# A change to a kernel

A Trainium2 kernel in raw Bass. Each change is traced through the code before it is run; then its result is given, and at the end why.

## The inputs

From the reference program:

~~~python
kernel_name = 'mk_gnn_preln_d2_gnn_r32_f59db1'
~~~

The reference program's inputs, by name, type and shape:

~~~text
x: float32 [3125, 48]
src: int32 [103125]
dst: int32 [103125]
edge_attr_48: float32 [103125, 48]
L0_gnn_eps: float32 [1]
L1_gnn_theta_w: float32 [48, 48]
L1_gnn_theta_b: float32 [48]
L1_gnn_phi_w: float32 [48, 48]
L1_gnn_phi_b: float32 [48]
~~~

## The kernel

This version passes the check below. Parts that the changes do not touch are left out, as marked.

~~~python
from contextlib import ExitStack
import concourse.bass as bass
from concourse import mybir
P = 128
ALU = mybir.AluOpType
ACT = mybir.ActivationFunctionType
F32 = mybir.dt.float32
F16 = mybir.dt.float16
BF16 = mybir.dt.bfloat16
I32 = mybir.dt.int32
AX_X = mybir.AxisListType.X
BIG = 3.0e38
LN_EPS = 1e-5
def gnn_two_layer_kernel(nc, x, src, src_cols, dst, edge_attr, eps, theta_t, theta_b, phi_t, phi_b, out):
    N, D = x.shape
    E = src.shape[0]
    COLS = -(-E // P)
    LAST = E - (P - 1) * COLS
    T = 31
    CHUNKS = COLS // T
    PAIRS = CHUNKS // 2
    A = -(-N // P)
    NT = N - (A - 1) * P
    FULL = (LAST // T) // 2
    assert COLS == CHUNKS * T and CHUNKS == 2 * PAIRS and FULL == PAIRS - 1 and 0 < LAST < COLS
    PB = 8
    TBL = 4
    Q = ((12, 12), (12, 12))
    G = tuple(tuple(T - q for q in pair) for pair in Q)
    QMAX = max(q for pair in Q for q in pair)
    SPLITS = 3
    H = -(-A // 2)
    BANK = 4
    BANKS = 3
    def odd_rows(q):
        return q // (q & -q)
    assert all(odd_rows(q) > 1 for pair in Q for q in pair) and QMAX <= BANK * BANKS and H * P <= 2048
    GROUPS = [(0, 5), (5, 9), (9, H)]
    NG = len(GROUPS)
    HALF = COLS // 2
    A2 = 2 * H
    assert A <= CHUNKS <= A2
    WHOLE = A // PB * PB
    NODES = [(a, a + PB) for a in range(0, WHOLE - PB, PB)]
    NODES += [(a, min(a + TBL, A)) for a in range(WHOLE - PB, A, TBL)]
    table_d = [nc.dram_tensor(f"table{L}_d", (A * P, D), F32) for L in range(2)]
    key_d = nc.dram_tensor("key_d", (COLS * P,), F16)
    scan_d = [nc.dram_tensor(f"scan{L}_d", (P * COLS, D), F32) for L in range(2)]
    with ExitStack() as ctx:
        def sb(name, shape, dt=F32):
            return ctx.enter_context(nc.sbuf_tensor(name, shape, dt))
        def psum(name, shape):
            return ctx.enter_context(nc.psum_tensor(name, shape, F32))
        def sem(name):
            return ctx.enter_context(nc.semaphore(name))
        dst_i = sb("dst_i", [P, COLS], I32)
        src_i = sb("src_i", [P, COLS], I32)
        same = sb("same", [P, COLS])
        penalty = sb("penalty", [P, COLS])
        dst_lo = sb("dst_lo", [P, COLS], BF16)
        dst_hi = sb("dst_hi", [P, COLS], BF16)
        mask = sb("mask", [P, COLS, 2], BF16)
        idx = [sb(f"idx{s}", [P, T], I32) for s in range(2)]
        gat = [sb(f"gat{s}", [P, G[0][s], D]) for s in range(2)]
        attr = [sb(f"attr{s}", [P, T, D]) for s in range(2)]
        msg = sb("msg", [P, D, T + 1])
        keep = sb("keep", [P, D, T + 1])
        state = [sb(f"state{s}", [P, D, T + 1]) for s in range(2)]
# ... lines 69 to 72 left out
        parts = sb("parts", [P, H, SPLITS, 2 * D], BF16)
        picked = sb("picked", [P, QMAX, 2, D])
        xin = sb("xin", [P, A, D])
        cen = sb("cen", [P, 2 * H, D])
        hid = sb("hid", [P, 2 * H, D])
        val = sb("val", [P, A, D])
        atab = sb("atab", [P, 2 * H, D])
        nstat = sb("nstat", [P, 4, A])
        hT = [sb(f"hT{g}", [65, PB * P]) for g in range(2)]
        wcat = sb("wcat", [65, 2 * D])
        eps_t = sb("eps_t", [P, 1])
        rowsel = sb("rowsel", [P, A2 * P], BF16)
        fixsel = sb("fixsel", [P, A2 * P])
        iota_f = sb("iota_f", [P, P])
        pidx = sb("pidx", [P, 1])
        ident = sb("ident", [P, P])
        shift = sb("shift", [P, P])
        wrap = sb("wrap", [P, P])
        pidx_b = sb("pidx_b", [P, 1], BF16)
        negj = sb("negj", [P, 1])
        node = sb("node", [P, A2])
        signs = sb("signs", [P, 2, A2])
        signed = sb("signed", [P, HALF], BF16)
        rowno = sb("rowno", [P, A2])
        last = sb("last", [P, 1])
        cum = sb("cum", [P, A])
        scratch = sb("scratch", [P, A])
# ... lines 100 to 104 left out
        through = [sb(f"through{L}", [P, D]) for L in range(2)]
# ... lines 106 to 110 left out
        fixpen = sb("fixpen", [P, A])
        banks = psum("banks", [P, 8, 512])
        ps_gat = [banks[:, BANKS * s:BANKS * (s + 1), :] for s in range(2)]
        ps_row, ps_small = banks[:, 6, :], banks[:, 7, :]
        ps_fix, ps_hT, ps_tab = banks[:, 0:4, :], banks[:, 4:6, :], banks[:, 6:8, :]
        edges_in = sem("edges_in")
        x_in = sem("x_in")
        cols_in = sem("cols_in")
        key_out = sem("key_out")
        key_in = [[sem(f"key_in{L}{s}") for s in range(2)] for L in range(2)]
        small_in = sem("small_in")
        w_in = sem("w_in")
        attr_in = [sem(f"attr_in{s}") for s in range(2)]
        table_out = [sem(f"table_out{L}") for L in range(2)]
        gathered = [[sem(f"gathered{L}{s}") for s in range(2)] for L in range(2)]
        stored = [[sem(f"stored{L}{s}") for s in range(2)] for L in range(2)]
        ends_in = [[sem(f"ends_in{L}{g}") for g in range(len(NODES))] for L in range(2)]
        out_done = sem("out_done")
        pads_set = sem("pads_set")
# ... lines 130 to 133 left out
        consts_ready = sem("consts_ready")
        var_ready = sem("var_ready")
        std_ready = sem("std_ready")
        table_ready = [sem(f"table_ready{L}") for L in range(2)]
        idx_ready = [sem(f"idx_ready{L}") for L in range(2)]
        summed = [sem(f"summed{L}") for L in range(2)]
        keys_made = sem("keys_made")
        key_ready = [sem(f"key_ready{L}") for L in range(2)]
        onehot_ready = [sem(f"onehot_ready{L}") for L in range(2)]
        groups_done = [sem(f"groups_done{L}") for L in range(2)]
        psum_read = [sem(f"psum_read{L}") for L in range(2)]
        half_summed = sem("half_summed")
        part_cast = [sem(f"part_cast{L}") for L in range(2)]
        rest_ready = [sem(f"rest_ready{L}") for L in range(2)]
        rowsel_ready = sem("rowsel_ready")
        row_mm = sem("row_mm")
        row_read = sem("row_read")
        cum_ready = sem("cum_ready")
        msg_ready = [sem(f"msg_ready{L}") for L in range(2)]
# ... lines 153 to 163 left out
        hid_ready = sem("hid_ready")
        hT_mm = sem("hT_mm")
        hT_copied = sem("hT_copied")
        tab_mm = sem("tab_mm")
        tab_copied = sem("tab_copied")
        out_ready = sem("out_ready")
        chunk_begun = sem("chunk_begun")
        dve_step = sem("dve_step")
        block = ctx.enter_context(nc.Block())
        dst_rows = dst[0:(P - 1) * COLS].rearrange("(p t) -> p t", p=P - 1)
        attr_head = edge_attr[0:(P - 1) * COLS, :].rearrange("(p t) f -> p (t f)", p=P - 1)
        attr_full = bass.AP(edge_attr.tensor, 0, [[COLS * D, P], [1, LAST * D]])
        def full_cols(v):
            return bass.AP(v.tensor, 0, [[COLS, P], [1, LAST]])
        def scan_rows(L):
            return scan_d[L].ap().rearrange("(p t) f -> p (t f)", p=P)
        def node_rows(v):
            return v[0:(A - 1) * P, :].rearrange("(a b) f -> b a f", b=P)
        def key_view(L, s):
            rows_ = odd_rows(Q[L][s])
            w = Q[L][s] * P // rows_
            return keyb[s][:, 0:rows_ * (w + 2)].rearrange("p (r c) -> p r c", c=w + 2)[:, :, 0:w]
        def pair_view(tile, a, b):
            return tile[:, a:b + b % 2, :].rearrange("p (h z) f -> p h (z f)", z=2)
        @block.sync
        def _(sp):
            sp.dma_start(xin[:, 0:A - 1, :], node_rows(x)).then_inc(x_in, 16)
            sp.wait_ge(pads_set, 1)
            sp.dma_start(xin[0:NT, A - 1, :], x[(A - 1) * P:N, :]).then_inc(x_in, 16)
            sp.dma_start(rows[0][:].rearrange("p t f -> p (t f)").bitcast(I32)[:, 0:COLS],
                         src_cols.rearrange("c p -> (c p)").rearrange("(q c) -> q c", q=P)).then_inc(cols_in, 16)
            for tile, v in ((src_i, src), (dst_i, dst)):
                head = v[0:(P - 1) * COLS].rearrange("(p t) -> p t", p=P - 1)
                sp.dma_start(tile[:, 0:LAST], full_cols(v)).then_inc(edges_in, 16)
                sp.dma_start(tile[0:P - 1, LAST:COLS], head[:, LAST:COLS]).then_inc(edges_in, 16)
                if tile is src_i:
                    sp.wait_ge(keys_made, 1)
                    sp.dma_start(key_d.ap().rearrange("(q c) -> q c", q=P),
                                 rows[1][:].rearrange("p t f -> p (t f)").bitcast(F16)[:, 0:COLS]).then_inc(key_out, 16)
            def load_key(L, k, s):
                n = Q[L][s] * P
                sp.dma_start(keyraw[s][:, 0:n], key_d.ap()[bass.ds((k * T + G[L][s]) * P, n)].unsqueeze(0).to_broadcast([P, n])
                             ).then_inc(key_in[L][s], 16)
# ... lines 207 to 225 left out
            def store_chunk(L, i, s):
                sp.wait_ge(unpacked[L], 2 * i + s + 1)
                sp.dma_start(scan_rows(L)[:, bass.ds((2 * i + s) * T * D, T * D)],
                             rows[s][:].rearrange("p t f -> p (t f)")).then_inc(stored[L][s], 16)
            def store_table(L, tile, a, b, n):
                sp.wait_ge(table_ready[L], n)
                sp.dma_start(table_d[L].ap().rearrange("(a b) f -> b a f", b=P)[:, a:b, :], tile[:, a:b, :]).then_inc(table_out[L], 16)
            def next_key(L, i, s):
                sp.wait_ge(key_ready[L], 2 * i + s + 1)
                load_key(L, 2 * i + s + 2, s)
            store_table(0, hid, 0, A, 1)
            with sp.Fori(0, FULL - 1) as i:
                for s in range(2):
                    next_key(0, i, s)
                    sp.wait_ge(msg_ready[0], 2 * i + s + 1)
                    sp.dma_start(attr[s][:].rearrange("p t f -> p (t f)"),
                                 attr_full[:, bass.ds((2 * (i + 1) + s) * T * D, T * D)]).then_inc(attr_in[s], 16)
# ... lines 243 to 266 left out
            for g, (a, b) in enumerate(NODES):
                sp.wait_ge(out_ready, g + 1)
                if a < A - 1:
                    e = min(b, A - 1)
                    sp.dma_start(node_rows(out)[:, a:e, :], val[:, a:e, :]).then_inc(out_done, 16)
                if b == A:
                    sp.dma_start(out[(A - 1) * P:N, :], val[0:NT, A - 1, :]).then_inc(out_done, 16)
            sp.wait_ge(out_done, 16 * (sum(a < A - 1 for a, _ in NODES) + 1))
        @block.gpsimd
        def _(pool):
            nc.gpsimd.iota(pidx[:], [[0, 1]], base=0, channel_multiplier=1, allow_small_or_imprecise_dtypes=True)
            nc.gpsimd.iota(iota_f[:], [[1, P]], base=0, channel_multiplier=0, allow_small_or_imprecise_dtypes=True)
            nc.gpsimd.iota(node[:], [[P, A2]], base=0, channel_multiplier=1, allow_small_or_imprecise_dtypes=True
                           ).then_inc(iota_done, 1)
            nc.gpsimd.iota(fixsel[:], [[1, A2 * P]], base=0, channel_multiplier=0, allow_small_or_imprecise_dtypes=True
                           ).then_inc(numbers_done, 1)
            def gather_chunk(L, i, s):
                pool.wait_ge(idx_ready[L], 2 * i + s + 1)
                pool.sem_inc(chunk_begun, 1)
                to = gat[s] if L == 0 else attr[s]
                for t in range(G[L][s]):
                    nc.gpsimd.indirect_dma_start(
                        out=to[:, t, :], out_offset=None, in_=table_d[L].ap(),
                        in_offset=bass.IndirectOffsetOnAxis(ap=idx[s][:, t:t + 1], axis=0),
                    ).then_inc(gathered[L][s], 16)
            for L in range(2):
                pool.wait_ge(table_out[L], 16 * (1 if L == 0 else len(NODES)))
                with pool.Fori(0, PAIRS) as i:
                    for s in range(2):
                        gather_chunk(L, i, s)
                for s in range(2):
                    pool.wait_ge(stored[L][s], 16 * PAIRS)
                pool.wait_ge(end_ready, 1)
                if L == 1:
                    pool.wait_ge(hid_ready, len(NODES))
                for g, (a0, a1) in enumerate(NODES):
                    for a in range(a0, a1):
                        nc.gpsimd.indirect_dma_start(
                            out=val[:, a, :], out_offset=None, in_=scan_d[L].ap(),
                            in_offset=bass.IndirectOffsetOnAxis(ap=end_i[:, a:a + 1], axis=0),
                        ).then_inc(ends_in[L][g], 16)
        @block.scalar
        def _(act):
            def load_idx(L, i, s):
                nc.scalar.copy(idx[s][:, 0:G[L][s]], src_i[:, bass.ds((2 * i + s) * T, G[L][s])]).then_inc(idx_ready[L], 1)
            def rebase_key(L, i, s):
                act.wait_ge(key_in[L][s], 16 * (i + 1))
                nc.scalar.activation(key_view(L, s), keyraw[s][:, 0:Q[L][s] * P].rearrange("p (r c) -> p r c", r=odd_rows(Q[L][s])),
                                     ACT.Identity, bias=negj[:]).then_inc(key_ready[L], 1)
            def root(n, a, b):
                act.wait_ge(var_ready, n)
                nc.scalar.activation(nstat[:, 3, a:b], nstat[:, 2, a:b], ACT.Sqrt).then_inc(std_ready, 1)
            def cast_part(L, g, n, tile, a, b):
                if n:
                    act.wait_ge(rest_ready[L], (SPLITS - 1) * g + n)
                nc.scalar.copy(parts[:, a // 2:-(-b // 2), n, :], pair_view(tile if n == 0 else atab, a, b)).then_inc(part_cast[L], 1)
            def count_row(k, half):
                act.wait_ge(row_mm, 2 * k + half + 1)
                if half == 0:
                    nc.scalar.copy(rowno[:, bass.ds(k, 1)], ps_row[:, HALF:HALF + 1])
                act.wait_ge(row_read, 2 * k + half + 1)
                nc.scalar.activation(signed[:], ps_row[:, 0:HALF], ACT.Sign, bias=node[:, bass.ds(k, 1)], scale=-1.0,
                                     accum_out=signs[:, half, bass.ds(k, 1)]).then_inc(row_read, 1)
            act.sem_inc(row_read, 1)
            act.wait_ge(edges_in, 64)
            for s in range(2):
                load_idx(0, 0, s)
            root(1, 0, A)
            act.wait_ge(consts_ready, 1)
            rebase_key(0, 0, 0)
            act.wait_ge(table_ready[0], 1)
            for n in range(SPLITS):
                cast_part(0, 0, n, hid, 0, A)
            rebase_key(0, 0, 1)
            def rows_free(L, i):
                for s in range(2):
                    act.wait_ge(stored[L][s], 16 * (i + 1))
            def chunk(L, i, s, more):
                k = 2 * i + s
                nc.scalar.activation(keep[:, :, 1:T + 1], same[:, bass.ds(k * T, T)].unsqueeze(1).to_broadcast([P, D, T]), ACT.Copy,
                                     scale=(1.0, BIG)[L], bias=(0.0, -BIG)[L])
                if L == 0:
                    count_row(k, 0)
                act.wait_ge(summed[L], k + 1)
                if L == 1:
                    act.wait_ge(gathered[L][s], 16 * G[L][s] * (i + 1))
                if L == 0 and more:
                    load_idx(L, i + 1, s)
                nc.scalar.activation(msg[:, :, 1:T + 1].rearrange("p f t -> p t f"), attr[s][:],
                                     ACT.Relu if L == 0 else ACT.Copy).then_inc(msg_ready[L], 1)
                if L == 0:
                    count_row(k, 1)
                if more:
                    if L == 1:
                        act.wait_ge(msg_ready[L], k + 1)
                        load_idx(L, i + 1, s)
                    rebase_key(L, i + 1, s)
                act.wait_ge(scanned[L], k + 1)
                nc.scalar.copy(rows[s][:], state[s][:, :, 1:T + 1].rearrange("p f t -> p t f")).then_inc(unpacked[L], 1)
            def chunks(L):
                with act.Fori(0, PAIRS - 1) as i:
                    for s in range(2):
                        chunk(L, i, s, True)
                    rows_free(L, i)
                for s in range(2):
                    chunk(L, PAIRS - 1, s, False)
            act.wait_ge(flags_ready, 1)
            act.wait_ge(key_out, 16)
            chunks(0)
            for s in range(2):
                load_idx(1, 0, s)
                rebase_key(1, 0, s)
            def cast_rests(g):
                for n in range(1, SPLITS):
                    cast_part(1, g, n, cen, *NODES[g])
            root(2, *NODES[0])
            for g, (a, b) in enumerate(NODES):
                if g:
                    cast_rests(g - 1)
                act.wait_ge(hT_mm, g + 1)
                nc.scalar.copy(hT[g % 2][0:D, 0:(b - a) * P].rearrange("f (k e) -> f k e", k=-(-(b - a) // TBL)),
                               ps_hT[0:D, 0:-(-(b - a) // TBL), 0:min(b - a, TBL) * P]).then_inc(hT_copied, 1)
                if g + 1 < len(NODES):
                    root(g + 3, *NODES[g + 1])
                act.wait_ge(tab_mm, g + 1)
                for z, tile in enumerate((cen, hid)):
                    n = min(b - a, TBL)
                    last_copy = nc.scalar.copy(
                        tile[:, a:b, :].rearrange("p (k a) f -> p k a f", a=n),
                        ps_tab[:, 0:(b - a) // n, 0:n * 2 * D].rearrange("p k (a c f) -> p k a c f", a=n, c=2)[:, :, :, z, :])
                last_copy.then_inc(table_ready[1], 1)
                act.wait_ge(table_ready[1], g + 1)
                cast_part(1, g, 0, cen, a, b)
            cast_rests(len(NODES) - 1)
            rows_free(0, PAIRS - 1)
            act.wait_ge(keep_set, 2)
            chunks(1)
        @block.vector
        def _(dve):
            steps = [0]
            def step(ins):
                steps[0] += 1
                ins.then_inc(dve_step, 1)
                dve.wait_ge(dve_step, steps[0])
            def over_features(v, n=A):
                return v.unsqueeze(2).to_broadcast([P, n, D])
            def layernorm_relu(n, a, b):
                x_, c, h = xin[:, a:b, :], cen[:, a:b, :], hid[:, a:b, :]
                total, mean, var, std = (nstat[:, j, a:b] for j in range(4))
                step(nc.vector.tensor_reduce(total, x_, AX_X, ALU.add))
                step(nc.vector.tensor_scalar(mean, total, 1.0 / D, None, ALU.mult))
                step(nc.vector.tensor_tensor(c, x_, over_features(mean, b - a), ALU.subtract))
                step(nc.vector.tensor_tensor(h, c, c, ALU.mult))
                step(nc.vector.tensor_reduce(total, h, AX_X, ALU.add))
                nc.vector.tensor_scalar(var, total, 1.0 / D, LN_EPS, ALU.mult, ALU.add).then_inc(var_ready, 1)
                dve.wait_ge(std_ready, n)
                step(nc.vector.reciprocal(mean, std))
                return nc.vector.scalar_tensor_tensor(h, c, 0.0, over_features(mean, b - a), ALU.max, ALU.mult)
            def take_rest(L, g, n, tile, a, b):
                dve.wait_ge(part_cast[L], SPLITS * g + n + 1)
                v = pair_view(tile if n == 0 else atab, a, b)
                nc.vector.tensor_tensor(pair_view(atab, a, b), v, parts[:, a // 2:-(-b // 2), n, :], ALU.subtract).then_inc(rest_ready[L], 1)
            nc.vector.memset(src_i[:, LAST:COLS], 0)
            nc.vector.memset(dst_i[:, LAST:COLS], N)
            nc.vector.memset(wcat[:], 0.0)
            nc.vector.memset(edge_i[:], -1)
            nc.vector.memset(xin[:, A - 1, :], 0.0).then_inc(pads_set, 1)
            nc.vector.memset(hid[:, A:A2, :], 0.0)
            dve.wait_ge(iota_done, 1)
            nc.vector.tensor_scalar(negj[:], pidx[:], -1.0, None, ALU.mult)
            nc.vector.tensor_copy(pidx_b[:], pidx[:])
            nc.vector.tensor_scalar(node[:], node[:], 0.5, None, ALU.add).then_inc(consts_ready, 1)
            dve.wait_ge(cols_in, 16)
            cols_i = rows[0][:].rearrange("p t f -> p (t f)").bitcast(I32)[:, 0:COLS]
            low_i, high_i = (v[:].rearrange("p f t -> p (f t)").bitcast(I32)[:, 0:COLS] for v in state)
            keys = rows[1][:].rearrange("p t f -> p (t f)").bitcast(F16)[:, 0:COLS]
            nc.vector.tensor_scalar(low_i, cols_i, P - 1, None, ALU.bitwise_and)
            step(nc.vector.tensor_scalar(high_i, cols_i, 8, 7, ALU.logical_shift_right, ALU.logical_shift_left))
            nc.vector.tensor_tensor(keys, high_i, low_i, ALU.add).then_inc(keys_made, 1)
            dve.wait_ge(x_in, 32)
            layernorm_relu(1, 0, A).then_inc(table_ready[0], 1)
            def onehot_of(L, s, h):
                return nc.vector.tensor_scalar(onehot[:, h, 0:Q[L][s] * P], key_view(L, s), float(h * P), None, ALU.is_equal)
            def onehots(L, k, s):
                dve.wait_ge(key_ready[L], k + 1)
                for j, (a, b) in enumerate(GROUPS):
                    dve.wait_ge(groups_done[L], NG * k + j + 1)
                    for h in range(a, b):
                        last_one = onehot_of(L, s, h)
                    last_one.then_inc(onehot_ready[L], 1)
            dve.sem_inc(psum_read[0], 2)
            dve.sem_inc(psum_read[1], 2)
            dve.wait_ge(key_ready[0], 1)
            for j, (a, b) in enumerate(GROUPS):
                for h in range(a, b):
                    last_one = onehot_of(0, 0, h)
                    if h < SPLITS - 1:
                        take_rest(0, 0, h, hid, 0, A)
                last_one.then_inc(onehot_ready[0], 1)
            dve.wait_ge(small_in, 16 * 7)
            dve.wait_ge(edges_in, 64)
            dve.wait_ge(numbers_done, 1)
            nc.vector.tensor_copy(last[:], dst_i[:, COLS - 1:COLS])
            step(nc.vector.tensor_copy(edge[:], edge_i[:]))
            step(nc.vector.tensor_scalar(rowsel[:], fixsel[:], edge[:, 1:2], None, ALU.is_ge))
            nc.vector.tensor_scalar(low_i, dst_i[:], P - 1, None, ALU.bitwise_and)
            step(nc.vector.tensor_scalar(high_i, dst_i[:], 7, 7, ALU.logical_shift_right, ALU.logical_shift_left))
            nc.vector.tensor_copy(dst_lo[:], low_i)
            nc.vector.tensor_copy(dst_hi[:], high_i)
            step(nc.vector.scalar_tensor_tensor(rowsel[:], fixsel[:], last[:], rowsel[:], ALU.is_lt, ALU.mult))
            nc.vector.memset(same[:, 0:1], 0.0).then_inc(rowsel_ready, 1)
            nc.vector.tensor_tensor(same[:, 1:COLS], dst_i[:, 1:COLS], dst_i[:, 0:COLS - 1], ALU.is_equal).then_inc(flags_ready, 1)
            step(nc.vector.tensor_scalar(low_i, src_i[:], P, 7, ALU.bitwise_and, ALU.logical_shift_right))
            nc.vector.tensor_copy(mask[:, :, 1], low_i)
            nc.vector.tensor_scalar(mask[:, :, 0], low_i, -1.0, 1.0, ALU.mult, ALU.add)
            nc.vector.memset(state[1][:, :, T], 0.0)
            step(nc.vector.memset(keep[:, :, 0], 0.0))
            def constants():
                for h in hT:
                    step(nc.vector.memset(h[:], 0.0))
                    nc.vector.memset(h[64:65, :], 1.0)
                nc.vector.memset(carryT[:, 0:1], 0.0)
                nc.vector.memset(carry[:, D:D + 1], 1.0)
                nc.vector.tensor_scalar(ident[:], iota_f[:], pidx[:], None, ALU.is_equal)
                nc.vector.tensor_scalar(shift[:], iota_f[:], -1.0, pidx[:], ALU.add, ALU.is_equal)
                step(nc.vector.tensor_scalar(wrap[:], iota_f[:], float(P - 1), pidx[:], ALU.add, ALU.is_equal))
                step(nc.vector.tensor_scalar(eps_t[:], eps_t[:], 1.0, None, ALU.add))
                step(nc.vector.scalar_tensor_tensor(xin[:], hid[:, 0:A, :], eps_t[:], xin[:], ALU.mult, ALU.add))
                dve.wait_ge(w_in, 64)
                nc.vector.tensor_tensor(wcat[0:D, 0:D], wcat[0:D, 0:D], wcat[0:D, D:2 * D], ALU.subtract)
# ... lines 497 to 509 left out
            def scan_chunk(L, i, s):
                k = 2 * i + s
                dve.wait_ge(msg_ready[L], k + 1)
                nc.vector.tensor_copy(msg[:, :, 0], state[1 - s][:, :, T]).then_inc(carried[L], 1)
                dve.wait_ge(carried[L], k + 1)
                ops = (ALU.mult, ALU.add) if L == 0 else (ALU.add, ALU.max)
                flat = [v[:].rearrange("p f t -> p (f t)") for v in (state[s], keep, msg)]
                nc.vector.tensor_tensor_scan(flat[0], flat[1], flat[2], 0.0, *ops).then_inc(scanned[L], 1)
                dve.wait_ge(scanned[L], k + 1)
# ... lines 519 to 534 left out
            def sum_chunk(L, i, s, attr_dmas):
                k = 2 * i + s
                own, q = attr[s][:, G[L][s]:T, :], Q[L][s]
                if L == 0:
                    pick(L, i, s)
                    dve.wait_ge(attr_in[s], 16 * (i + attr_dmas))
                    nc.vector.tensor_tensor(own, own, picked[:, 0:q, 0, :], ALU.add).then_inc(half_summed, 1)
                    dve.wait_ge(half_summed, k + 1)
                    nc.vector.tensor_tensor(own, own, picked[:, 0:q, 1, :], ALU.add)
                    dve.wait_ge(gathered[0][s], 16 * G[L][s] * (i + 1))
                    theirs = attr[s][:, 0:G[L][s], :]
                    nc.vector.tensor_tensor(theirs, theirs, gat[s][:], ALU.add).then_inc(summed[L], 1)
                else:
                    pick(L, i, s)
                    nc.vector.tensor_tensor(own, picked[:, 0:q, 0, :], picked[:, 0:q, 1, :], ALU.add).then_inc(summed[L], 1)
            def layer(L):
                with dve.Fori(0, PAIRS - 1) as i:
                    for s in range(2):
                        onehots(L, 2 * i + s + 1, 1 - s)
                        sum_chunk(L, i, s, 1)
                        scan_chunk(L, i, s)
                i = PAIRS - 1
                for s in range(2):
                    if s == 0:
                        onehots(L, 2 * i + 1, 1)
                    if L == 0:
                        (constants, cut_segments)[s]()
                    sum_chunk(L, i, s, 2 if 0 < LAST - (2 * FULL + s) * T < T else 1)
                    scan_chunk(L, i, s)
# ... lines 564 to 567 left out
            step(nc.vector.tensor_scalar(scratch[:], rowno[:, 0:A], float(COLS), None, ALU.mult))
            nc.vector.tensor_tensor(cum[:], cum[:], scratch[:], ALU.add).then_inc(cum_ready, 1)
            dve.wait_ge(cum_ready, 1)
            step(nc.vector.tensor_scalar(scratch[:], cum[:], -1.0, 0.0, ALU.add, ALU.max))
# ... lines 572 to 575 left out
            def stitch(L):
                nc.vector.tensor_copy(trail[:], state[1][:, :, T]).then_inc(trail_ready, 1)
                dve.wait_ge(trail_mm, L + 1)
                nc.vector.tensor_copy(trailT[:], ps_small[0:D, 0:P])
                step(nc.vector.tensor_copy(throughT[L][:], ps_small[0:D, P:2 * P]))
                ops = (ALU.mult, ALU.add) if L == 0 else (ALU.add, ALU.max)
                nc.vector.tensor_tensor_scan(carryT[:, 1:P + 1], throughT[L][:], trailT[:], 0.0, *ops).then_inc(carryT_ready, 1)
                dve.wait_ge(carry_mm, L + 1)
                nc.vector.tensor_copy(carry[:, 0:D], ps_small[:, 0:D]).then_inc(carry_ready, 1)
            def fix(a, b):
                n = b - a
                o = a % PB * (D + 1)
                return ps_fix[:, a // PB, o:o + n * (D + 1)].rearrange("p (a f) -> p a f", a=n)
            def take_rests(g):
                for n in range(SPLITS - 1):
                    take_rest(1, g, n, cen, *NODES[g])
# ... lines 592 to 595 left out
            for a in range(0, A, PB):
                b = min(a + PB, A)
                step(nc.vector.tensor_tensor(xin[:, a:b, :], xin[:, a:b, :], fix(a, b)[:, :, 0:D], ALU.add))
            for g, (a, b) in enumerate(NODES):
                dve.wait_ge(ends_in[0][g], 16 * (b - a))
                v = val[:, a:b, :]
                step(nc.vector.tensor_tensor(v, v, over_features(has[:, a:b], b - a), ALU.mult))
                step(nc.vector.tensor_tensor(xin[:, a:b, :], xin[:, a:b, :], v, ALU.add))
                layernorm_relu(g + 2, a, b).then_inc(hid_ready, 1)
                if g:
                    take_rests(g - 1)
            take_rests(len(NODES) - 1)
            nc.vector.memset(keep[:, :, 0], -BIG)
            nc.vector.memset(state[1][:, :, T], 0.0).then_inc(keep_set, 2)
            layer(1)
            stitch(1)
            dve.wait_ge(fix_mm, 2)
            for g, (a, b) in enumerate(NODES):
                n = b - a
                c, f, ps = cen[:, a:b, :], fixpen[:, a:b], fix(a, b)
                step(nc.vector.tensor_scalar(f, ps[:, :, D], BIG, -BIG, ALU.mult, ALU.add))
                step(nc.vector.tensor_tensor(c, ps[:, :, 0:D], f.unsqueeze(2).to_broadcast([P, n, D]), ALU.add))
            for g, (a, b) in enumerate(NODES):
# ... lines 619 to 622 left out
                step(nc.vector.tensor_tensor(v, v, over_features(has[:, a:b], b - a), ALU.mult))
                nc.vector.tensor_tensor(v, v, xin[:, a:b, :], ALU.add).then_inc(out_ready, 1)
        @block.tensor
        def _(pe):
            def find_row(k, half):
                pe.wait_ge(rowsel_ready, 1)
                pe.wait_ge(row_read, 2 * k + half + 1)
                sel, cols = rowsel[:, bass.ds(k * P, P)], slice(half * HALF, (half + 1) * HALF)
                if half == 0:
                    nc.tensor.matmul(ps_row[:, HALF:HALF + 1], sel, pidx_b[:], start=True, stop=True)
                nc.tensor.matmul(ps_row[:, 0:HALF], sel, dst_lo[:, cols], start=True, stop=False)
                nc.tensor.matmul(ps_row[:, 0:HALF], sel, dst_hi[:, cols], start=False, stop=True).then_inc(row_mm, 1)
            for L in range(2):
                pe.sem_inc(groups_done[L], NG)
            def gather_chunk(L, i, s):
                k = 2 * i + s
                for j, (a, b) in enumerate(GROUPS):
                    pe.wait_ge(onehot_ready[L], NG * k + j + 1)
                    if j == 0:
                        pe.wait_ge(psum_read[L], k + 1)
                    for h in range(a, b):
                        w = D * min(A - 2 * h, 2)
                        for q in range(Q[L][s]):
                            for n in range(SPLITS):
                                o = q % BANK * 2 * D
                                last_one = nc.tensor.matmul(
                                    ps_gat[s][:, q // BANK, o:o + w], onehot[:, h, q * P:(q + 1) * P], parts[:, h, n, 0:w],
                                    start=(h == 0 and q % BANK == 0 and n == 0),
                                    stop=(h == H - 1 and n == SPLITS - 1 and (q % BANK == BANK - 1 or q == Q[L][s] - 1)))
                    last_one.then_inc(groups_done[L], 1)
                    if L == 0 and j:
                        find_row(k, j - 1)
            def layer(L):
                pe.wait_ge(part_cast[L], SPLITS * (1 if L == 0 else len(NODES)))
                with pe.Fori(0, PAIRS) as i:
                    for s in range(2):
                        gather_chunk(L, i, s)
            def stitch(L):
                pe.wait_ge(trail_ready, L + 1)
                nc.tensor.transpose(ps_small[0:D, 0:P], trail[:], ident[:])
                nc.tensor.transpose(ps_small[0:D, P:2 * P], through[L][:], ident[:]).then_inc(trail_mm, 1)
                pe.wait_ge(carryT_ready, L + 1)
                nc.tensor.transpose(ps_small[:, 0:D], carryT[:, 0:P], ident[0:D, 0:D]).then_inc(carry_mm, 1)
                pe.wait_ge(carry_ready, L + 1)
                for a in range(A):
                    o = (a % PB) * (D + 1)
                    last_one = nc.tensor.matmul(ps_fix[:, a // PB, o:o + D + 1], fixsel[:, a * P:(a + 1) * P], carry[:],
                                                start=True, stop=True)
                last_one.then_inc(fix_mm, 1)
            layer(0)
            pe.wait_ge(cum_ready, 1)
            nc.tensor.matmul(ps_row[:, 0:A], shift[:], cum[:], start=True, stop=False)
            nc.tensor.matmul(ps_row[:, 1:A], wrap[:], cum[:, 0:A - 1], start=False, stop=True).then_inc(cum_mm, 1)
            stitch(0)
            for g, (a, b) in enumerate(NODES):
                pe.wait_ge(hid_ready, g + 1)
                if g:
                    pe.wait_ge(hT_copied, g)
                for n in range(b - a):
                    last_one = nc.tensor.transpose(ps_hT[0:D, n // TBL, n % TBL * P:(n % TBL + 1) * P], hid[:, a + n, :], ident[:])
                last_one.then_inc(hT_mm, 1)
                pe.wait_ge(hT_copied, g + 1)
                if g:
                    pe.wait_ge(table_ready[1], g)
                for n in range(b - a):
                    o = n % TBL * 2 * D
# ... lines 689 to 693 left out
def kernel(x, src, dst, edge_attr_48, L0_gnn_eps, L1_gnn_theta_w, L1_gnn_theta_b, L1_gnn_phi_w, L1_gnn_phi_b):
# ... lines 695 to 708 left out
    for name, a in ins.items():
        a = _np.ascontiguousarray(a)
        arrays[f"in_{name}_dram"] = a
        args.append(nc.dram_tensor(f"in_{name}_dram", a.shape, _mybir.dt.from_np(a.dtype), kind="ExternalInput").ap())
    out = nc.dram_tensor("out_dram", tuple(_np.shape(x)), F32, kind="ExternalOutput").ap()
# ... lines 714 to 717 left out
~~~

## The check

Each version is built for the chip and then run in the instruction-level simulator with its race detector on. The run must end, and the outputs must be finite and agree with the reference within bounds. A version can fail by a data race, a semaphore race, a deadlock, NaN or inf, wrong values, a read of memory that it has not written, or a refusal by the build. The simulator fills memory that was never written with NaN and refuses most reads of bytes that still belong to an earlier tile.

## Change 1, to the kernel above

~~~diff
--- before.py
+++ after.py
@@ -37,9 +37,12 @@
     assert all(odd_rows(q) > 1 for pair in Q for q in pair) and QMAX <= BANK * BANKS and H * P <= 2048
     GROUPS = [(0, 5), (5, 9), (9, H)]
     NG = len(GROUPS)
+    CENTRE = N // 2
+    assert N - CENTRE <= 2048
     HALF = COLS // 2
     A2 = 2 * H
     assert A <= CHUNKS <= A2
+    FIRST = [(0, H - H % 2), (H - H % 2, A)]
     WHOLE = A // PB * PB
     NODES = [(a, a + PB) for a in range(0, WHOLE - PB, PB)]
     NODES += [(a, min(a + TBL, A)) for a in range(WHOLE - PB, A, TBL)]
@@ -56,9 +59,7 @@
         dst_i = sb("dst_i", [P, COLS], I32)
         src_i = sb("src_i", [P, COLS], I32)
         same = sb("same", [P, COLS])
-        penalty = sb("penalty", [P, COLS])
-        dst_lo = sb("dst_lo", [P, COLS], BF16)
-        dst_hi = sb("dst_hi", [P, COLS], BF16)
+        dst_c = sb("dst_c", [P, COLS], F16)
         mask = sb("mask", [P, COLS, 2], BF16)
         idx = [sb(f"idx{s}", [P, T], I32) for s in range(2)]
         gat = [sb(f"gat{s}", [P, G[0][s], D]) for s in range(2)]
@@ -81,14 +82,14 @@
         hT = [sb(f"hT{g}", [65, PB * P]) for g in range(2)]
         wcat = sb("wcat", [65, 2 * D])
         eps_t = sb("eps_t", [P, 1])
-        rowsel = sb("rowsel", [P, A2 * P], BF16)
+        rowsel = sb("rowsel", [P, A2 * P], F16)
         fixsel = sb("fixsel", [P, A2 * P])
         iota_f = sb("iota_f", [P, P])
         pidx = sb("pidx", [P, 1])
         ident = sb("ident", [P, P])
         shift = sb("shift", [P, P])
         wrap = sb("wrap", [P, P])
-        pidx_b = sb("pidx_b", [P, 1], BF16)
+        pidx_h = sb("pidx_h", [P, 1], F16)
         negj = sb("negj", [P, 1])
         node = sb("node", [P, A2])
         signs = sb("signs", [P, 2, A2])
@@ -114,7 +115,7 @@
         ps_row, ps_small = banks[:, 6, :], banks[:, 7, :]
         ps_fix, ps_hT, ps_tab = banks[:, 0:4, :], banks[:, 4:6, :], banks[:, 6:8, :]
         edges_in = sem("edges_in")
-        x_in = sem("x_in")
+        x_in = [sem(f"x_in{g}") for g in range(2)]
         cols_in = sem("cols_in")
         key_out = sem("key_out")
         key_in = [[sem(f"key_in{L}{s}") for s in range(2)] for L in range(2)]
@@ -169,6 +170,8 @@
         out_ready = sem("out_ready")
         chunk_begun = sem("chunk_begun")
         dve_step = sem("dve_step")
+        blocks_ready = sem("blocks_ready")
+        masks_ready = sem("masks_ready")
         block = ctx.enter_context(nc.Block())
         dst_rows = dst[0:(P - 1) * COLS].rearrange("(p t) -> p t", p=P - 1)
         attr_head = edge_attr[0:(P - 1) * COLS, :].rearrange("(p t) f -> p (t f)", p=P - 1)
@@ -185,13 +188,16 @@
             return keyb[s][:, 0:rows_ * (w + 2)].rearrange("p (r c) -> p r c", c=w + 2)[:, :, 0:w]
         def pair_view(tile, a, b):
             return tile[:, a:b + b % 2, :].rearrange("p (h z) f -> p h (z f)", z=2)
+        block_i = msg[:].rearrange("p f t -> p (f t)").bitcast(I32)[:, 0:COLS]
         @block.sync
         def _(sp):
-            sp.dma_start(xin[:, 0:A - 1, :], node_rows(x)).then_inc(x_in, 16)
-            sp.wait_ge(pads_set, 1)
-            sp.dma_start(xin[0:NT, A - 1, :], x[(A - 1) * P:N, :]).then_inc(x_in, 16)
             sp.dma_start(rows[0][:].rearrange("p t f -> p (t f)").bitcast(I32)[:, 0:COLS],
                          src_cols.rearrange("c p -> (c p)").rearrange("(q c) -> q c", q=P)).then_inc(cols_in, 16)
+            cut = FIRST[0][1]
+            sp.dma_start(xin[:, 0:cut, :], node_rows(x)[:, 0:cut, :]).then_inc(x_in[0], 16)
+            sp.dma_start(xin[:, cut:A - 1, :], node_rows(x)[:, cut:A - 1, :]).then_inc(x_in[1], 16)
+            sp.wait_ge(pads_set, 1)
+            sp.dma_start(xin[0:NT, A - 1, :], x[(A - 1) * P:N, :]).then_inc(x_in[1], 16)
             for tile, v in ((src_i, src), (dst_i, dst)):
                 head = v[0:(P - 1) * COLS].rearrange("(p t) -> p t", p=P - 1)
                 sp.dma_start(tile[:, 0:LAST], full_cols(v)).then_inc(edges_in, 16)
@@ -233,7 +239,8 @@
             def next_key(L, i, s):
                 sp.wait_ge(key_ready[L], 2 * i + s + 1)
                 load_key(L, 2 * i + s + 2, s)
-            store_table(0, hid, 0, A, 1)
+            for g, (a, b) in enumerate(FIRST):
+                store_table(0, hid, a, b, g + 1)
             with sp.Fori(0, FULL - 1) as i:
                 for s in range(2):
                     next_key(0, i, s)
@@ -280,6 +287,9 @@
                            ).then_inc(iota_done, 1)
             nc.gpsimd.iota(fixsel[:], [[1, A2 * P]], base=0, channel_multiplier=0, allow_small_or_imprecise_dtypes=True
                            ).then_inc(numbers_done, 1)
+            pool.wait_ge(blocks_ready, 1)
+            nc.gpsimd.tensor_copy(mask[:, :, 1], block_i)
+            nc.gpsimd.tensor_scalar(mask[:, :, 0], block_i, -1.0, 1.0, ALU.mult, ALU.add).then_inc(masks_ready, 1)
             def gather_chunk(L, i, s):
                 pool.wait_ge(idx_ready[L], 2 * i + s + 1)
                 pool.sem_inc(chunk_begun, 1)
@@ -290,7 +300,7 @@
                         in_offset=bass.IndirectOffsetOnAxis(ap=idx[s][:, t:t + 1], axis=0),
                     ).then_inc(gathered[L][s], 16)
             for L in range(2):
-                pool.wait_ge(table_out[L], 16 * (1 if L == 0 else len(NODES)))
+                pool.wait_ge(table_out[L], 16 * len((FIRST, NODES)[L]))
                 with pool.Fori(0, PAIRS) as i:
                     for s in range(2):
                         gather_chunk(L, i, s)
@@ -331,10 +341,11 @@
             act.wait_ge(edges_in, 64)
             for s in range(2):
                 load_idx(0, 0, s)
-            root(1, 0, A)
+            for g, (a, b) in enumerate(FIRST):
+                root(g + 1, a, b)
             act.wait_ge(consts_ready, 1)
             rebase_key(0, 0, 0)
-            act.wait_ge(table_ready[0], 1)
+            act.wait_ge(table_ready[0], len(FIRST))
             for n in range(SPLITS):
                 cast_part(0, 0, n, hid, 0, A)
             rebase_key(0, 0, 1)
@@ -379,15 +390,15 @@
             def cast_rests(g):
                 for n in range(1, SPLITS):
                     cast_part(1, g, n, cen, *NODES[g])
-            root(2, *NODES[0])
+            root(3, *NODES[0])
             for g, (a, b) in enumerate(NODES):
-                if g:
-                    cast_rests(g - 1)
+                if g > 1:
+                    cast_rests(g - 2)
                 act.wait_ge(hT_mm, g + 1)
                 nc.scalar.copy(hT[g % 2][0:D, 0:(b - a) * P].rearrange("f (k e) -> f k e", k=-(-(b - a) // TBL)),
                                ps_hT[0:D, 0:-(-(b - a) // TBL), 0:min(b - a, TBL) * P]).then_inc(hT_copied, 1)
                 if g + 1 < len(NODES):
-                    root(g + 3, *NODES[g + 1])
+                    root(g + 4, *NODES[g + 1])
                 act.wait_ge(tab_mm, g + 1)
                 for z, tile in enumerate((cen, hid)):
                     n = min(b - a, TBL)
@@ -397,7 +408,8 @@
                 last_copy.then_inc(table_ready[1], 1)
                 act.wait_ge(table_ready[1], g + 1)
                 cast_part(1, g, 0, cen, a, b)
-            cast_rests(len(NODES) - 1)
+            for g in range(len(NODES) - 2, len(NODES)):
+                cast_rests(g)
             rows_free(0, PAIRS - 1)
             act.wait_ge(keep_set, 2)
             chunks(1)
@@ -434,8 +446,8 @@
             nc.vector.memset(hid[:, A:A2, :], 0.0)
             dve.wait_ge(iota_done, 1)
             nc.vector.tensor_scalar(negj[:], pidx[:], -1.0, None, ALU.mult)
-            nc.vector.tensor_copy(pidx_b[:], pidx[:])
-            nc.vector.tensor_scalar(node[:], node[:], 0.5, None, ALU.add).then_inc(consts_ready, 1)
+            nc.vector.tensor_copy(pidx_h[:], pidx[:])
+            nc.vector.tensor_scalar(node[:], node[:], 0.5 - CENTRE, None, ALU.add).then_inc(consts_ready, 1)
             dve.wait_ge(cols_in, 16)
             cols_i = rows[0][:].rearrange("p t f -> p (t f)").bitcast(I32)[:, 0:COLS]
             low_i, high_i = (v[:].rearrange("p f t -> p (f t)").bitcast(I32)[:, 0:COLS] for v in state)
@@ -443,8 +455,11 @@
             nc.vector.tensor_scalar(low_i, cols_i, P - 1, None, ALU.bitwise_and)
             step(nc.vector.tensor_scalar(high_i, cols_i, 8, 7, ALU.logical_shift_right, ALU.logical_shift_left))
             nc.vector.tensor_tensor(keys, high_i, low_i, ALU.add).then_inc(keys_made, 1)
-            dve.wait_ge(x_in, 32)
-            layernorm_relu(1, 0, A).then_inc(table_ready[0], 1)
+            for g, (a, b) in enumerate(FIRST):
+                dve.wait_ge(x_in[g], 16 * (g + 1))
+                layernorm_relu(g + 1, a, b).then_inc(table_ready[0], 1)
+            dve.wait_ge(edges_in, 64)
+            nc.vector.tensor_scalar(block_i, src_i[:], P, 7, ALU.bitwise_and, ALU.logical_shift_right).then_inc(blocks_ready, 1)
             def onehot_of(L, s, h):
                 return nc.vector.tensor_scalar(onehot[:, h, 0:Q[L][s] * P], key_view(L, s), float(h * P), None, ALU.is_equal)
             def onehots(L, k, s):
@@ -464,23 +479,17 @@
                         take_rest(0, 0, h, hid, 0, A)
                 last_one.then_inc(onehot_ready[0], 1)
             dve.wait_ge(small_in, 16 * 7)
-            dve.wait_ge(edges_in, 64)
             dve.wait_ge(numbers_done, 1)
             nc.vector.tensor_copy(last[:], dst_i[:, COLS - 1:COLS])
             step(nc.vector.tensor_copy(edge[:], edge_i[:]))
             step(nc.vector.tensor_scalar(rowsel[:], fixsel[:], edge[:, 1:2], None, ALU.is_ge))
-            nc.vector.tensor_scalar(low_i, dst_i[:], P - 1, None, ALU.bitwise_and)
-            step(nc.vector.tensor_scalar(high_i, dst_i[:], 7, 7, ALU.logical_shift_right, ALU.logical_shift_left))
-            nc.vector.tensor_copy(dst_lo[:], low_i)
-            nc.vector.tensor_copy(dst_hi[:], high_i)
-            step(nc.vector.scalar_tensor_tensor(rowsel[:], fixsel[:], last[:], rowsel[:], ALU.is_lt, ALU.mult))
-            nc.vector.memset(same[:, 0:1], 0.0).then_inc(rowsel_ready, 1)
+            nc.vector.tensor_scalar(dst_c[:], dst_i[:], float(-CENTRE), None, ALU.add)
+            nc.vector.scalar_tensor_tensor(rowsel[:], fixsel[:], last[:], rowsel[:], ALU.is_lt, ALU.mult).then_inc(rowsel_ready, 1)
+            nc.vector.memset(same[:, 0:1], 0.0)
             nc.vector.tensor_tensor(same[:, 1:COLS], dst_i[:, 1:COLS], dst_i[:, 0:COLS - 1], ALU.is_equal).then_inc(flags_ready, 1)
-            step(nc.vector.tensor_scalar(low_i, src_i[:], P, 7, ALU.bitwise_and, ALU.logical_shift_right))
-            nc.vector.tensor_copy(mask[:, :, 1], low_i)
-            nc.vector.tensor_scalar(mask[:, :, 0], low_i, -1.0, 1.0, ALU.mult, ALU.add)
             nc.vector.memset(state[1][:, :, T], 0.0)
             step(nc.vector.memset(keep[:, :, 0], 0.0))
+            dve.wait_ge(masks_ready, 1)
             def constants():
                 for h in hT:
                     step(nc.vector.memset(h[:], 0.0))
@@ -601,10 +610,11 @@
                 v = val[:, a:b, :]
                 step(nc.vector.tensor_tensor(v, v, over_features(has[:, a:b], b - a), ALU.mult))
                 step(nc.vector.tensor_tensor(xin[:, a:b, :], xin[:, a:b, :], v, ALU.add))
-                layernorm_relu(g + 2, a, b).then_inc(hid_ready, 1)
-                if g:
-                    take_rests(g - 1)
-            take_rests(len(NODES) - 1)
+                layernorm_relu(g + 3, a, b).then_inc(hid_ready, 1)
+                if g > 1:
+                    take_rests(g - 2)
+            for g in range(len(NODES) - 2, len(NODES)):
+                take_rests(g)
             nc.vector.memset(keep[:, :, 0], -BIG)
             nc.vector.memset(state[1][:, :, T], 0.0).then_inc(keep_set, 2)
             layer(1)
@@ -629,9 +639,8 @@
                 pe.wait_ge(row_read, 2 * k + half + 1)
                 sel, cols = rowsel[:, bass.ds(k * P, P)], slice(half * HALF, (half + 1) * HALF)
                 if half == 0:
-                    nc.tensor.matmul(ps_row[:, HALF:HALF + 1], sel, pidx_b[:], start=True, stop=True)
-                nc.tensor.matmul(ps_row[:, 0:HALF], sel, dst_lo[:, cols], start=True, stop=False)
-                nc.tensor.matmul(ps_row[:, 0:HALF], sel, dst_hi[:, cols], start=False, stop=True).then_inc(row_mm, 1)
+                    nc.tensor.matmul(ps_row[:, HALF:HALF + 1], sel, pidx_h[:], start=True, stop=True)
+                nc.tensor.matmul(ps_row[:, 0:HALF], sel, dst_c[:, cols], start=True, stop=True).then_inc(row_mm, 1)
             for L in range(2):
                 pe.sem_inc(groups_done[L], NG)
             def gather_chunk(L, i, s):
~~~

### Trace

1. The diff in order.
 - CENTRE, FIRST: node ranges cut at `H - H % 2`, plus an fp16 range assertion.
 - `penalty`, `dst_lo`, `dst_hi` go; `dst_c` (F16) arrives. `rowsel` becomes F16, and `pidx_b` becomes `pidx_h`.
 - `x_in` becomes two semaphores; `blocks_ready` and `masks_ready` are new; `block_i` is an I32 view of `msg`.
 - sync: the `src_cols` load goes first, x is loaded in three DMAs, and the layer 0 table is stored in two parts.
 - gpsimd: builds `mask` from `block_i`; the `table_out` target is 16 * len.
 - scalar: roots are renumbered, `table_ready[0]` is awaited at 2, and `cast_rests` runs two groups behind.
 - vector: layernorm in two parts, `block_i`, `dst_c`, `rowsel_ready` moved, `take_rests` two groups behind.
 - tensor: one matmul with `dst_c` instead of two.

2. Sizes. `A <= CHUNKS <= 2H` with CHUNKS even gives CHUNKS = 2H. GROUPS ends (9, H), so H > 9 and A is at least 19. For A = 20, NODES is (0,8), (8,12), (12,16), (16,20): K = 4. In general K is at least 3. SBUF use falls: 8 bytes per column go and 2 come back.

3. x loads. `x_in[0]` gets one DMA and is awaited at 16. `x_in[1]` gets two and is awaited at `16 * (g + 1)` = 32. The memset of `xin[:, A - 1, :]` is covered by `pads_set`, and the piece `cut:A - 1` does not touch that column. This agrees.

4. Roots. Layer 0 uses n = 1, 2. Layer 1's DVE uses `g + 3`, and ACT uses `root(3, *NODES[0])` and `root(g + 4, *NODES[g + 1])`, so group g+1 has number g+4 on both sides. The two halves of layer 0 use disjoint slices of `nstat`, `cen` and `hid`. The stores wait for `table_ready[0]` at 1 and 2; Pool waits for 32, the sum of both.

5. Does the early `dve.wait_ge(edges_in, 64)` close a cycle? Sync issues the dst loads after `keys_made`, which DVE increments before the layernorm. The ACT roots need edges_in too, which does not depend on them. There is no cycle in the printed lines; lines 207 to 225 are left out.

6. `block_i` and mask. DVE writes `block_i` after edges_in, and Pool reads it after `blocks_ready`. Both Pool operands are SBUF, so the PSUM ban does not apply. `msg` has the same shape as `state`, whose views of COLS words already fit. Could ACT overwrite `msg` while Pool reads it? ACT's first write waits for `summed[0]`, which DVE increments only after `dve.wait_ge(masks_ready, 1)`. `masks_ready` sits on the second Pool instruction; each core takes its share of the instructions in order, so the first copy is covered as well. Mask's reader `pick` is left out, but it is called after that wait.

7. Centred keys. `dst_c` holds dst - CENTRE, with magnitude at most 2048, exact in fp16. `rowsel` is one-hot for nodes below N, so each sum is one exact product. `node` becomes n + 0.5 - CENTRE, so the sign of the difference is unchanged. Columns of nodes n >= N select no row and yield 0: previously the sign of n + 0.5 was positive, and n + 0.5 - CENTRE is positive too. Both matmul operands are F16. Each output starts and stops alone, so clearing the bank's bits loses no sum. Whether the left-out lines use `node` cannot be seen.

8. `rowsel_ready` now rides on the `scalar_tensor_tensor`. The first `rowsel` write is stepped, `last` precedes a stepped instruction, and `dst_c` comes before the incrementing instruction on DVE. PE's reads are covered.

9. Layer 1 rests: what does `part_cast[1]` count? DVE waits `dve.wait_ge(part_cast[L], SPLITS * g + n + 1)`, with SPLITS = 3. That formula takes the casts to come in order g, n: group 0's n = 0, 1, 2, then group 1's. Old ACT order: cast(0,0), then at g = 1 `cast_rests(0)` gives (0,1) and (0,2), then (1,0). Counts 1, 2, 3, 4 match the formula.

10. New ACT order by hand. g = 0: cast(0,0) → 1. g = 1: `if g > 1` is false, cast(1,0) → 2. g = 2: `cast_rests(0)` gives (0,1) → 3 and (0,2) → 4, then (2,0) → 5. g = 3: (1,1) → 6, (1,2) → 7, (3,0) → 8. Tail for K = 4: (2,1) → 9, (2,2) → 10, (3,1) → 11, (3,2) → 12.

11. DVE against those counts. `take_rest(1, 0, 0)` waits for 1: cast(0,0), right. `take_rest(1, 0, 1)` waits for 2, which cast(1,0) already supplies; the cast it needs, (0,1), is count 3. Middle: take(1,1) waits for 5, given by (2,0), but needs 6. Tail: take(2,1) waits for 8, given by (3,0), but needs 9. take(3,0) waits for 10 and take(3,1) for 11, which suffice.

12. Does another edge order take(0,1) after cast(0,1)? ACT's cast(0,1) waits `rest_ready[1] >= 1`, incremented by take(0,0). So both ACT's write of `parts[:, 0:4, 1, :]` and DVE's read of the same bytes become free once take(0,0) has run, on two engines with no wait between them. Between take(0,0) and take(0,1) DVE has only the wait for 2. The last preceding DVE wait on ACT otherwise is `std_ready` for group 2, incremented in ACT's g = 1, before cast(0,1). Nothing orders the read after the write.

13. Other consequences. take(0,1) reads `atab`, which take(0,0) has just written; the chain through ACT used to order that, and now it does not. The Trainium skill's VectorE page says the drain does not make a same-engine read-after-write safe. take(0,1) also overwrites `atab` in place while ACT's cast(0,1) reads `atab`, another unordered pair. The `parts` bytes were written in layer 0, so stale finite values would be read, not NaN.

14. Deadlock instead? ACT at g = 2 waits for take(0,0) and take(0,1), which DVE reaches after layernorm 2, whose root(5) was done in ACT's g = 1. take(1,0) needs 4 and take(1,1) needs 5, both from ACT's g = 2. The tail targets are reached as in step 11. No cycle. All `part_cast[1]` increments come from ACT in order, so the semaphore itself is not ambiguous; the wait target is simply too small.

15. Weighing: the layer 0 edits close. The delay of `cast_rests` changes the order of the casts while `SPLITS * g + n + 1` keeps the old one, leaving `parts` split 1 and `atab` accessed by ACT and DVE without order at group 0. That holds on every schedule, since no happens-before edge exists. Wrong values could follow, but the race detector should report the unordered pair first. The forecast is a data race.

Verdict before the run: it fails with a data race (chance of passing: 3 in 100).

### Result

The version failed with a data race.

~~~text
RaceCondition: Single-core race (core 0)
READ(atab) without proper synchronization with prior op WRITE(atab) which is DVE instruction #620, but this READ is only synchronized with DVE instructions through #618.
Prior Instruction I-1419 : DVE TensorTensor wait:S[part_cast1]>=1 out=[dt.float32@atab_set:[[1248, 128], [1, 384]]] in=[dt.float32@cen_set:[[1248, 128], [1, 384]], dt.bfloat16@parts_set:[[3744, 128], [288, 4], [1, 96]]] op=AluOpType.subtract  update:S[rest_ready1]++1
Current Instruction I-1421 : DVE TensorTensor wait:S[part_cast1]>=2 out=[dt.float32@atab_set:[[1248, 128], [1, 384]]] in=[dt.float32@atab_set:[[1248, 128], [1, 384]], dt.bfloat16@parts_set+96:[[3744, 128], [288, 4], [1, 96]]] op=AluOpType.subtract  update:S[rest_ready1]++1
~~~

## Trying a fix

Step 11 names the short target and step 13 the atab pair. I-1419 is take(0,0), DVE #620; I-1421 is take(0,1), whose wait for 2 on part_cast1 is met by cast(1,0). Second takes need one count more, except in the last group.

~~~diff
--- before.py
+++ after.py
@@ -436,5 +436,6 @@
                 return nc.vector.scalar_tensor_tensor(h, c, 0.0, over_features(mean, b - a), ALU.max, ALU.mult)
             def take_rest(L, g, n, tile, a, b):
-                dve.wait_ge(part_cast[L], SPLITS * g + n + 1)
+                late = int(L == 1 and n > 0 and g < len(NODES) - 1)
+                dve.wait_ge(part_cast[L], SPLITS * g + n + 1 + late)
                 v = pair_view(tile if n == 0 else atab, a, b)
                 nc.vector.tensor_tensor(pair_view(atab, a, b), v, parts[:, a // 2:-(-b // 2), n, :], ALU.subtract).then_inc(rest_ready[L], 1)
~~~

Cast (g,1) is count 3g + 3 before the last group and 3g + 2 in it, now matched. First takes wait for 3g + 1, at or past their cast. The risk is deadlock: every awaited cast needs only earlier takes, and ACT reaches it after layernorms already issued. In the last group one count more would await a cast needing that same take, so it is excluded. A pass is likely; a fault later in layer 1 could still show. Chance of passing: 90 in 100.

The patched version passed the check.

The run confirms the recounted targets and shows no second fault behind the first; the patched version was not run on a chip. The patch cures the fault: each take again waits for its own cast or a later one. The two-group delay stays. As in the failing version, first takes after group 0 wait two counts past their own cast, more order than needed. PE's total is unaffected, and the printed lines show no other place to mend.

## Why change 1 failed

A wait for at least n on a shared semaphore covers a piece of work only if n cannot be reached without that work's increment. The change moved `cast_rests` but not the formula in `take_rest`. Before the change, the awaited cast itself waited on `rest_ready` for the preceding take, so one chain through ACT ordered both the `parts` read and the `atab` read-after-write on DVE.

A chip would likely be harmed (not run): `parts` may be read stale, and the Trainium skill's VectorE page says the DRAIN does not make a same-engine read-after-write safe.

The trace in hindsight. Steps 9 to 12 decided it; step 13 names the `atab` pair of the message.

Step 15 is incomplete in "accessed by ACT and DVE without order at group 0": those pairs are unordered too, but the message reports two DVE instructions, as step 13 had said. Its limit to group 0 also falls short of step 11, where take(1,1) and take(2,1) are awaited one too low.

The patched version leaves the layer 0 edits alone and passes, which settles for this check the doubts of steps 5 to 7, including the reader `pick` and the sync lines left out. The group count of 4 was an example in step 2, but `atab_set:[[1248, 128]` gives 26 blocks of 48 (D = 48 from [1, 384] over 8), so H = 13, A is 25 or 26, and `NODES` has 5 groups. The tail of steps 10 and 11 therefore does not describe this run: (4,0) is increment 11 and (3,1) is increment 12, so take(3,1), which waits for 11 in the failing version, is also one too low, where step 11 says it suffices.

To carry over. When a change reorders the increments of a semaphore shared by several pieces of work, list the new increment order and compare it with every wait formula, including the same-engine orders that ran through the other engine.
